# A change to a kernel

A Trainium2 kernel in Tile. Each change is traced through the code before it is run; then its result is given, and at the end why.

## The inputs

From the reference program:

~~~python
kernel_name = 'mk_conv_attn_hybrid_d4_conv_nchw256_880e36'
~~~

The reference program's inputs, by name, type and shape:

~~~text
x: float32 [2, 256, 48, 48]
L0_conv_ln_g: float32 [256]
L0_conv_ln_b: float32 [256]
L0_conv_pos_scale: float32 [1]
L0_conv_in_proj_w: float32 [1024, 256]
L0_conv_out_proj_w: float32 [256, 512]
L0_conv_conv_w_f: float32 [512, 4]
L0_conv_conv_b_f: float32 [512]
L0_conv_xproj_w_f: float32 [48, 512]
L0_conv_dtproj_w_f: float32 [512, 16]
L0_conv_dtproj_b_f: float32 [512]
L0_conv_A_log_f: float32 [512, 16]
L0_conv_D_f: float32 [512]
L0_conv_conv_w_b: float32 [512, 4]
L0_conv_conv_b_b: float32 [512]
L0_conv_xproj_w_b: float32 [48, 512]
L0_conv_dtproj_w_b: float32 [512, 16]
L0_conv_dtproj_b_b: float32 [512]
L0_conv_A_log_b: float32 [512, 16]
L0_conv_D_b: float32 [512]
L1_conv_Wqkv: float32 [256, 768]
L1_conv_bqkv: float32 [768]
L1_conv_dw_w: float32 [256, 1, 3, 3]
L1_conv_dw_b: float32 [256]
L1_conv_Wproj: float32 [256, 256]
L1_conv_bproj: float32 [256]
L1_conv_bn1_g: float32 [256]
L1_conv_bn1_b: float32 [256]
L1_conv_bn1_m: float32 [256]
L1_conv_bn1_v: float32 [256]
L1_conv_alpha1: float32 [1]
L1_conv_Wfc1: float32 [256, 2048]
L1_conv_bfc1: float32 [2048]
L1_conv_Wfc2: float32 [2048, 256]
L1_conv_bfc2: float32 [256]
L1_conv_bn2_g: float32 [256]
L1_conv_bn2_b: float32 [256]
L1_conv_bn2_m: float32 [256]
L1_conv_bn2_v: float32 [256]
L1_conv_alpha2: float32 [1]
L2_attn_W_embed: float32 [3, 768, 256]
L2_attn_b_embed: float32 [3, 768]
L2_attn_W_out: float32 [256, 768]
L2_attn_b_out: float32 [256]
L2_ffn_W_gat: float32 [256, 16]
L2_ffn_att_src: float32 [4, 4]
L2_ffn_att_dst: float32 [4, 4]
L2_ffn_b_gat: float32 [16]
L2_ffn_ln_gamma: float32 [16]
L2_ffn_ln_beta: float32 [16]
L2_ffn_W1: float32 [4, 256, 512]
L2_ffn_b1: float32 [4, 512]
L2_ffn_W2: float32 [4, 512, 256]
L2_ffn_b2: float32 [4, 256]
L2_ffn_edge_index: int32 [2, 1048576]
L3_attn_q_weight: float32 [256, 256]
L3_ffn_gate_w: float32 [256, 8]
L3_ffn_gate_b: float32 [8]
L3_ffn_w1: float32 [8, 256, 1024]
L3_ffn_b1: float32 [8, 1024]
L3_ffn_w2: float32 [8, 1024, 256]
L3_ffn_b2: float32 [8, 256]
~~~

## The kernel

This version passes the check below. Parts that the changes do not touch are left out, as marked.

~~~python
from contextlib import ExitStack
from itertools import chain, islice
import numpy as np
import concourse.bass as bass
import concourse.tile as tile
from concourse import bass_isa, mybir
from concourse._compat import with_exitstack
from concourse.masks import make_identity
F32 = mybir.dt.float32
I32 = mybir.dt.int32
BF16 = mybir.dt.bfloat16
AF = mybir.ActivationFunctionType
ALU = mybir.AluOpType
AX = mybir.AxisListType
PSUM = bass.MemoryType.PSUM
DRAM = bass.MemoryType.DRAM
P = 128
NB, C, HH, WW = 2, 256, 48, 48
L = HH * WW
T = NB * L
NT = T // P
W = 384
NCH = L // W
# ... lines 24 to 37 left out
class Env:
    def __init__(self, ctx, tc, p):
        nc = self.nc = tc.nc
        self.tc, self.p, self.n_pools = tc, p, 0
        const = ctx.enter_context(tc.tile_pool(name="const", bufs=1))
        self.const = const
        self.dram = ctx.enter_context(tc.tile_pool(name="dram", bufs=1, space=DRAM))
        self.vec = const.tile([P, _NV], F32, name="vec")
        nc.sync.dma_start(self.vec, p["vecs"])
        self.ident = const.tile([P, P], F32, name="ident")
        make_identity(nc, self.ident)
        self.mean_c = const.tile([P, P], F32, name="mean_c")
        nc.vector.memset(self.mean_c, 1.0 / C)
        self.eps = {}
        for e in (1e-5, 1e-6):
# ... lines 53 to 59 stand in the diff
            self.hmask = const.tile([P, P], F32, name="hmask")
            same_block(self, wp, self.hmask, 5, 32**-0.5)
        self.gn = const.tile([P, NB, 2, 2], F32, name="gn")
        self.st = const.tile([P, NB, 2, NCH, 6], F32, name="st")
        self.qc_d = self.dram.tile([P, NCH, 2, W], F32, name="qc_d")
        self.gm_d = self.dram.tile([3, 2, P, 2 * C], F32, name="gm_d")
        self.ub = const.tile([P, 3, 2, 2], F32, name="ub")
# ... lines 67 to 69 left out
    def v(self, name, a=0, n=None):
        off, w = _VOFF[name]
        n = w - a if n is None else n
        return self.vec[:, off + a : off + a + n]
def bc(ap, shape, axis):
    return ap.unsqueeze(axis).to_broadcast(shape)
def layernorm(E, wp, ps, src, dst, eps):
    nc = E.nc
    w = src.shape[2]
    half = wp.tile([P, w], F32, tag="ln_half", name="ln_half")
    nc.vector.tensor_tensor(half, src[:, 0, :], src[:, 1, :], ALU.add)
    yield
    mp = ps.tile([P, w], F32, tag="ln", name="ln_mean")
    nc.tensor.matmul(mp, lhsT=E.mean_c, rhs=half, start=True, stop=True)
    nc.vector.tensor_tensor(dst, src, bc(mp, [P, 2, w], 1), ALU.subtract)
# ... lines 85 to 89 left out
    vp = ps.tile([P, w], F32, tag="ln", name="ln_var")
    nc.tensor.matmul(vp, lhsT=E.mean_c, rhs=half, start=True, stop=True)
    rs = wp.tile([P, w], F32, tag="ln_rs", name="ln_rs")
    nc.scalar.activation(rs, vp, AF.Sqrt, bias=E.eps[eps])
    nc.vector.reciprocal(rs, rs)
    nc.vector.tensor_tensor(dst, dst, bc(rs, [P, 2, w], 1), ALU.mult)
    yield
# ... lines 97 to 107 stand in the diff
    mv = wp.tile([P, 2, 2], F32, tag="mv", name="mv")
    for k in range(2):
        nc.vector.bn_aggr(mv[:, k, :], E.st[:, b, k])
    pg = bank()
    nc.tensor.matmul(pg, lhsT=E.gmat, rhs=mv[:, :, 0], start=True, stop=True)
    nc.vector.tensor_copy(gm, pg)
    yield
    dv = wp.tile([P, 2], F32, tag="dv", name="dv")
    nc.vector.tensor_tensor(dv, mv[:, :, 0], gm, ALU.subtract)
    nc.vector.tensor_tensor(dv, dv, dv, ALU.mult)
    nc.vector.tensor_tensor(dv, dv, mv[:, :, 1], ALU.add)
    gv = bank()
    nc.tensor.matmul(gv, lhsT=E.gmat, rhs=dv, start=True, stop=True)
    nc.scalar.activation(gr, gv, AF.Sqrt, bias=E.eps[1e-5])
    yield
# ... lines 123 to 168 stand in the diff
        vp = hold()
        for k in range(2):
            nc.tensor.matmul(vp, lhsT=E.mean_c, rhs=sq[:, k, :], start=k == 0, stop=k == 1)
        rs = up.tile([P, 2 * C], F32, tag="rs", name="rs")[:, :W]
        nc.scalar.activation(rs, vp, AF.Sqrt, bias=E.eps[1e-5])
        for k in range(2):
            nc.scalar.activation(
                pos[:, k, :], pos[:, k, :], AF.Identity, bias=E.v("ln_b", k, 1), scale=E.v("pos_scale")
            )
        yield
        nc.vector.reciprocal(rs, rs)
        yield
        nc.vector.tensor_tensor(h, h, bc(rs, [P, 2, W], 1), ALU.mult)
        for k in range(2):
            nc.vector.scalar_tensor_tensor(
# ... lines 184 to 210 stand in the diff
    for s in "fb":
        w_x[s] = big.tile([P, DB, 48], F32, name=f"w_x{s}")
        nc.sync.dma_start(w_x[s], p[f"xproj_wT_{s}"].rearrange("(k p) m -> p k m", p=P))
        w_dt[s] = big.tile([16, 512], F32, name=f"w_dt{s}")
        nc.sync.dma_start(w_dt[s], p[f"dtproj_wT_{s}"])
        nega[s] = big.tile([P, DB * NS], F32, name=f"nega{s}")
        nc.scalar.activation(nega[s], E.v(f"A_log_{s}"), AF.Exp)
        nc.vector.tensor_scalar(nega[s], nega[s], -1.0, None, ALU.mult)
        w_d[s] = big.tile([P, DB, P], F32, name=f"w_d{s}")
        for d in range(DB):
# ... lines 221 to 237 stand in the diff
        nc.sync.dma_start(xw, xi_d[b][:, :, t0 + (0 if fwd else 3) : t0 + W + (3 if fwd else 6)])
        if (b, s) not in w_cv:
            w_cv[b, s] = taps(s)
        yield
        xs = wp.tile([P, DB, W], F32, tag="xs", name="xs")
        for d in range(DB):
            px = hold()
            for k in range(4):
                o = k if fwd else 3 - k
                nc.tensor.matmul(
# ... lines 248 to 258 stand in the diff
            nc.scalar.activation(y, y, AF.Silu)
        yield
        pj = hold()
        for d in range(DB):
# ... lines 263 to 275 stand in the diff
                pd, lhsT=w_dt[s][:, d * P : (d + 1) * P], rhs=pr[0:16, :], start=True, stop=True
            )
            nc.scalar.activation(ex[:, d, :], pd, AF.Abs, bias=E.v(f"dt_b_{s}", d, 1))
# ... lines 279 to 309 stand in the diff
            w_eo = []
            for k in range(3):
                rows = slice((z * 3 + k) * P, (z * 3 + k + 1) * P)
                t = up.tile([P, 2, W], F32, tag=("pos", "h", "sq")[k], name="w_eo")
                t = t.rearrange("p k w -> p (k w)")[:, : 2 * C]
                nc.sync.dma_start(t[:, 0:C], p["W_embed"][h, rows, :])
                nc.sync.dma_start(t[:, C:], p["W_outT"][rows, :])
                w_eo.append(t)
            yield
            pg = ps.tile([P, 2 * C], F32, tag="mm", name="pg")
            for k in range(3):
                nc.tensor.matmul(
                    pg, lhsT=w_eo[k][:, m * P : (m + 1) * P], rhs=w_eo[k], start=k == 0, stop=k == 2
                )
            if z == 0:
                part = up.tile([P, 2 * C], F32, tag="rs", name="part")
                nc.scalar.copy(part, pg)
            else:
                nc.vector.tensor_tensor(part, part, pg, ALU.add)
                nc.sync.dma_start(E.gm_d[h, m], part)
            yield
            pu = ps.tile([P, 2 * C], F32, tag="mm", name="pu")
# ... lines 332 to 345 left out
    def contexts():
        flat = w_in.rearrange("p k m -> p (k m)")
# ... lines 348 to 351 left out
        nc.scalar.activation(bkv, bkv, AF.Copy, scale=float(C))
        cx = up.tile([P, 2 * C], F32, tag="rs", name="cx")[:, :C]
        off = up.tile([P, 2], F32, tag="dv", name="off")
        nc.vector.tensor_tensor(off, E.gn[:, 0, 0], E.gn[:, 0, 1], ALU.mult)
        nc.vector.tensor_scalar(off, off, -1.0, None, ALU.mult)
# ... lines 357 to 365 stand in the diff
        for c in range(NCH):
            xn = normed(c)
            yield
            one_, two = (
                up.tile([P, 2, W], F32, tag=t, name="kv").rearrange("p k w -> p (k w)")
# ... lines 371 to 373 left out
            kv.append((one_[:, 2 * C :], two[:, 2 * C :]))
            for t in range(3):
                pk = ps.tile([P, 2 * C], F32, tag="mm", name="pk")
                for k in range(2):
                    nc.tensor.matmul(
                        pk, lhsT=xn[:, k, t * P : (t + 1) * P], rhs=wqkv[:, k, C:],
                        start=k == 0, stop=False,
                    )
                nc.tensor.matmul(pk, lhsT=E.mean_c[0:1, :], rhs=bkv, start=False, stop=True)
                nc.scalar.activation(kv[t][0], pk[:, :C], AF.Relu)
                nc.scalar.copy(kv[t][1], pk[:, C:])
                yield
            pc = ps.tile([P, C], F32, tag="mm", name="pc")
# ... lines 387 to 394 left out
            else:
                nc.vector.tensor_tensor(cx, cx, pc, ALU.add)
            yield
        cx = cx.rearrange("p (m w) -> p m w", m=2)
        nc.vector.tensor_tensor(cx, cx, bc(E.hmask, [P, 2, P], 1), ALU.mult)
        for c in range(NCH):
            xn = normed(c)
            yield
            q = up.tile([P, 2, W], F32, tag="h", name="q")
            for m in range(2):
                pq = hold()
                for k in range(2):
                    nc.tensor.matmul(
                        pq, lhsT=wqkv[:, k, m * P : (m + 1) * P], rhs=xn[:, k, :],
                        start=k == 0, stop=k == 1,
                    )
                nc.scalar.activation(q[:, m, :], pq, AF.Relu, bias=E.v("bq", m, 1))
                yield
            qc = up.tile([P, 2, W], F32, tag="sq", name="qc")
            for m in range(2):
                pi = hold()
                nc.tensor.matmul(pi, lhsT=cx[:, m, :], rhs=q[:, m, :], start=True, stop=True)
                nc.scalar.copy(qc[:, m, :], pi)
# ... lines 418 to 529 stand in the diff
    nc.gpsimd.iota(row, pattern=[[0, P]], base=0, channel_multiplier=1)
    nc.vector.tensor_single_scalar(row, row, bits, ALU.logical_shift_right)
    col = wp.tile([P, P], I32, tag="sb_col", name="sb_col")
    nc.gpsimd.iota(col, pattern=[[1, P]], base=0, channel_multiplier=0)
    nc.vector.tensor_single_scalar(col, col, bits, ALU.logical_shift_right)
    nc.vector.tensor_tensor(out, row, col, ALU.is_equal)
    nc.vector.tensor_scalar(out, out, value, None, ALU.mult)
def normalize_piece(E, wp, ps, c, eps=1e-5):
    cs = slice(c * W, (c + 1) * W)
    yield from layernorm(E, wp, ps, E.xres[:, :, cs], E.xn[:, :, cs], eps)
@with_exitstack
def layer1(ctx, E, edges):
    nc, tc, p = E.nc, E.tc, E.p
    NTB = L // P
    big = ctx.enter_context(tc.tile_pool(name="l1big", bufs=1))
    wp = ctx.enter_context(tc.tile_pool(name="l1w", bufs=2))
    gp = ctx.enter_context(tc.tile_pool(name="l1edge", bufs=1))
    lw = ctx.enter_context(tc.tile_pool(name="l1ln", bufs=1))
    wqkv = big.tile([P, 2, 768], F32, name="wqkv")
# ... lines 549 to 554 stand in the diff
    for j in "12":
        sc[j] = big.tile([P, 2], F32, name=f"sc{j}")
        of[j] = big.tile([P, 2], F32, name=f"of{j}")
        nc.scalar.activation(sc[j], E.v(f"bn{j}_v"), AF.Sqrt, bias=E.eps[1e-5])
# ... lines 559 to 561 left out
        nc.vector.tensor_tensor(of[j], E.v(f"bn{j}_b"), of[j], ALU.subtract)
        nc.vector.tensor_scalar(sc[j], sc[j], E.v(f"alpha{j}"), None, ALU.add)
    img = big.tile([P, 2, HH + 2, WW + 2], F32, name="img")
# ... lines 565 to 567 left out
    ps = ctx.enter_context(tc.tile_pool(name="l1ps", bufs=3, space=PSUM))
    pso = ctx.enter_context(tc.tile_pool(name="l1po", bufs=2, space=PSUM))
    psc = ctx.enter_context(tc.tile_pool(name="l1cx", bufs=1, space=PSUM))
    psn = ctx.enter_context(tc.tile_pool(name="l1pn", bufs=1, space=PSUM))
    n_list = 0
    def group_norm(b, c, n):
        ts = slice(b * L + c * W, b * L + (c + n) * W)
# ... lines 575 to 587 left out
    run(group_stats(E, wp, lambda: ps.tile([P, 2], F32, tag="mm", name="pg"), 1))
# ... lines 589 to 597 left out
        pk = ps.tile([P, 512], F32, tag="mm", name="pk")
# ... lines 599 to 620 left out
    for b in range(NB):
        xb = E.xres[:, :, b * L : (b + 1) * L]
        xn = E.xn[:, :, b * L : (b + 1) * L]
# ... lines 624 to 626 left out
                pq = ps.tile([P, W], F32, tag="mm", name="pq")
# ... lines 628 to 634 left out
                pi = ps.tile([P, W], F32, tag="mm", name="pi")
# ... lines 636 to 656 left out
        def project(c, dw):
            cs = slice(c * W, (c + 1) * W)
            t1 = wp.tile([P, 2, W], F32, tag="t1", name="t1")
            for m in range(2):
                pp = ps.tile([P, W], F32, tag="mm", name="pp")
# ... lines 662 to 674 left out
        def mlp(c, t1, midway, norm):
            def up(g):
# ... lines 677 to 679 left out
                    pf = ps.tile([P, W], F32, tag="mm", name="pf")
# ... lines 681 to 687 left out
            po = [pso.tile([P, W], F32, tag="po", name=f"po{m}") for m in range(2)]
            ready = up(0)
            for g in range(16 // FG):
                hid = ready
                if g + 1 < 16 // FG:
                    ready = up(g + 1)
# ... lines 694 to 711 left out
            cs = slice(c * W, (c + 1) * W)
# ... lines 713 to 717 left out
        for c in range(NCH):
# ... lines 719 to 725 left out
            norm = normalize_piece(E, lw, psn, b * NCH + c - 1) if b * NCH + c else iter(())
# ... lines 727 to 733 left out
def layer2_attn(ctx, E):
    nc, tc, p = E.nc, E.tc, E.p
    NH = 3
    S = L // NH
    ST, HW2 = S // P, S // 2
    scale = C**-0.5
    big = ctx.enter_context(tc.tile_pool(name="l2big", bufs=1))
    xn = E.xn
# ... lines 742 to 746 left out
    wp = ctx.enter_context(tc.tile_pool(name="l2w", bufs=2))
    ps = ctx.enter_context(tc.tile_pool(name="l2ps", bufs=3, space=PSUM))
    pss = ctx.enter_context(tc.tile_pool(name="l2pss", bufs=2, space=PSUM))
    psn = ctx.enter_context(tc.tile_pool(name="l2psn", bufs=1, space=PSUM))
# ... lines 751 to 755 left out
                pq = ps.tile([P, HW2], F32, tag="mm", name="pq")
# ... lines 757 to 765 left out
    for b in range(NB):
# ... lines 767 to 770 left out
            tp = ps.tile([P, C], F32, tag="mm", name="tp")
# ... lines 772 to 774 left out
        for h in range(NH):
# ... lines 776 to 778 left out
            for t in range(ST):
# ... lines 780 to 790 left out
                pr = wp.tile([P, S], F32, tag="pr", name="pr")
                sm = wp.tile([P, 1], F32, tag="sm", name="sm")
                nc.scalar.activation(
                    pr.rearrange("p (g w) -> p g w", g=2), sp[:, :, :HW2], AF.Exp,
                    bias=mx, scale=scale, accum_out=sm,
# ... lines 796 to 801 left out
                    tp = ps.tile([P, 3, P], F32, tag="mm", name="tp")
# ... lines 803 to 811 left out
            for m in range(2):
                for g in range(2):
                    gs = slice(g * HW2, (g + 1) * HW2)
                    po = ps.tile([P, HW2], F32, tag="mm", name="po")
                    for n in range(ST):
                        nc.tensor.matmul(
                            po, lhsT=xv[:, n, m * P : (m + 1) * P], rhs=pT[:, n, gs],
# ... lines 819 to 821 left out
            for m in range(2):
                for g in range(2):
                    o = t0 + h * S + g * HW2
                    py = ps.tile([P, HW2], F32, tag="mm", name="py")
# ... lines 826 to 834 left out
                    xr = E.xres[:, m, o : o + HW2]
                    nc.gpsimd.tensor_tensor(xr, xr, y, ALU.add)
LOW = -1e30
class Edges:
    NL, SLOT, FIRST, NO = 16, 64, 16, 64
    GROUPS = 32
    FLAG = 0x10000000
    def __init__(self, ctx, E):
# ... lines 843 to 845 left out
        keep = ctx.enter_context(tc.tile_pool(name="gkept", bufs=1))
# ... lines 847 to 849 left out
        self.left = keep.tile([P, self.NL], F32, name="left")
# ... lines 851 to 858 left out
    def sort_list(self, E, wp, j):
# ... lines 860 to 862 left out
        src, dst = (p["g_edge_index"][r].rearrange("(q f) -> q f", q=P) for r in range(2))
# ... lines 864 to 887 left out
    def sort_rest(self, E, wp):
        nc = E.nc
        NL, SLOT, FIRST, EP = self.NL, self.SLOT, self.FIRST, self.EP
# ... lines 891 to 914 left out
    def count_last(self, E):
# ... lines 916 to 919 left out
        with (
            tc.tile_pool(name="gcnt", bufs=1) as wp,
            tc.tile_pool(name="gcntps", bufs=1, space=PSUM) as ps,
# ... lines 923 to 953 left out
def target_maxima(E, edges, t_src, taken, best):
    nc, tc = E.nc, E.tc
    H, F = 4, t_src.shape[1]
# ... lines 957 to 960 left out
        tc.tile_pool(name="gmax", bufs=1) as wp,
        tc.tile_pool(name="gmaxps", bufs=2, space=PSUM) as ps,
# ... lines 963 to 977 left out
                    key = wp.tile([P, 1], F32, tag="key", name="key")
# ... lines 979 to 1012 left out
def add_edges(E, pools, keys, t_src, t_dst, lo_row, hi_row, fp, beside=None):
# ... lines 1014 to 1029 left out
    got = []
# ... lines 1031 to 1088 left out
        with tc.tile_pool(name="gnode", bufs=1) as wp:
# ... lines 1090 to 1097 left out
            st = wp.tile([P, NT, F], F32, name="st")
# ... lines 1099 to 1219 left out
        with tc.tile_pool(name="gsc", bufs=1) as wp:
# ... lines 1221 to 1270 left out
def layer2_ffn(ctx, E, edges):
# ... lines 1272 to 1274 left out
    big = ctx.enter_context(tc.tile_pool(name="l2fbig", bufs=1))
    xn = E.xn
# ... lines 1277 to 1288 left out
    wp = ctx.enter_context(tc.tile_pool(name="l2fw", bufs=2))
    ps = ctx.enter_context(tc.tile_pool(name="l2fps", bufs=2, space=PSUM))
    pso = ctx.enter_context(tc.tile_pool(name="l2fpo", bufs=1, space=PSUM))
    with (
        tc.tile_pool(name="l2fln", bufs=2) as lw,
        tc.tile_pool(name="l2fpl", bufs=2, space=PSUM) as psl,
# ... lines 1295 to 1301 left out
            ph = ps.tile([P, W], F32, tag="mm", name="ph")
# ... lines 1303 to 1330 left out
    for _ in pieces(BESIDE, EARLY):
# ... lines 1332 to 1348 left out
        xr = E.xres[:, :, c * W : (c + 1) * W]
# ... lines 1350 to 1354 left out
    def later(c, norms):
        gT = weights(c)
        po = [pso.tile([P, W], F32, tag=f"po{m}", name=f"po{m}") for m in range(2)]
# ... lines 1358 to 1372 left out
        for m in range(2):
            xr = E.xres[:, m, c * W : (c + 1) * W]
            nc.vector.tensor_tensor(xr, xr, po[m], ALU.add)
    n_late = T // W - EARLY
    joined = 0
    for i in range(n_late):
        done = [EARLY + i - 1] if i else []
# ... lines 1380 to 1386 left out
class Gate:
    NX, CAP, JT, TG = 8, 720, 6, 3
# ... lines 1389 to 1393 left out
        self.wp = wp
# ... lines 1395 to 1424 left out
        self.before = wp.tile([P, NX], F32, name="before")
# ... lines 1426 to 1430 left out
        gp = ps.tile([P, self.NX], F32, tag="ln", name="gp")
        nc.tensor.matmul(gp, lhsT=self.ones, rhs=self.both, start=True, stop=True)
        nc.vector.tensor_copy(self.gsum, gp)
    def take(self, E, c, lw, psl):
        nc = E.nc
        TG, NX = self.TG, self.NX
        xtok = lw.tile([P, TG, C], F32, tag="gate_x", name="gate_x")
        raw = lw.tile([P, TG, NX], F32, tag="gate_raw", name="gate_raw")
        st = lw.tile([P, TG, 6], F32, tag="gate_st", name="gate_st")
# ... lines 1440 to 1471 left out
    def place(self, E, a, b, ps):
# ... lines 1473 to 1480 left out
            def tile(shape, dtype, name, tag=None, bufs=None):
                if shape[1] != n:
                    return self.wp.tile(shape, dtype, tag=tag, name=name, bufs=bufs)
                most = [shape[0], NT // NB] + list(shape[2:])
                return self.wp.tile(most, dtype, tag=tag, name=name)[:, :n]
        pb = wp.tile(full, F32, tag="pb", name="pb")
# ... lines 1487 to 1500 left out
        run = wp.tile(full, F32, tag="run", name="run")
# ... lines 1502 to 1546 left out
        tb = ps.tile([JP, 2, NJ], F32, tag="ln", name="tb")
# ... lines 1548 to 1564 left out
def layer3_attn(E, gate, psl):
    nc, tc, p = E.nc, E.tc, E.p
    MT = L // P
    xn = E.xn
    with (
        tc.tile_pool(name="l3big", bufs=1) as big,
        tc.tile_pool(name="l3w", bufs=3) as wp,
        tc.tile_pool(name="l3tok", bufs=2) as tok,
        tc.tile_pool(name="l3lw", bufs=2) as lw,
        tc.tile_pool(name="l3ln1", bufs=1) as ln1,
        tc.tile_pool(name="l3ps", bufs=2, space=PSUM) as ps,
        tc.tile_pool(name="l3po", bufs=3, space=PSUM) as pso,
    ):
# ... lines 1578 to 1583 left out
        for b in range(NB):
# ... lines 1585 to 1587 left out
                tp = ps.tile([P, C], F32, tag="mm", name="tp")
# ... lines 1589 to 1595 left out
                    pq = ps.tile([P, W], F32, tag="mm", name="pq")
# ... lines 1597 to 1602 left out
            for c in range(NCH):
                po = [pso.tile([P, W], F32, tag="po", name=f"po{m}") for m in range(2)]
                for i in range(MT):
                    sp = ps.tile([P, W], F32, tag="mm", name="sp")
# ... lines 1607 to 1613 left out
                    at = wp.tile([P, W], F32, tag="at", name="at")
# ... lines 1615 to 1620 left out
                for m in range(2):
                    xr = E.xres[:, m, t0 + c * W : t0 + (c + 1) * W]
# ... lines 1623 to 1631 left out
def layer3(ctx, E):
# ... lines 1633 to 1637 left out
    keep = ctx.enter_context(tc.tile_pool(name="l3keep", bufs=1))
# ... lines 1639 to 1655 left out
    ready = weights(0)
    with (
        tc.tile_pool(name="l3gate", bufs=1) as gp,
        tc.tile_pool(name="l3ln", bufs=1, space=PSUM) as psl,
# ... lines 1660 to 1664 left out
    with (
        tc.tile_pool(name="l3x", bufs=2) as wp,
        tc.tile_pool(name="l3xps", bufs=2, space=PSUM) as ps,
    ):
# ... lines 1669 to 1691 left out
        for e in range(NX):
            w1, w2, b2 = ready
            if e + 1 < NX:
                ready = weights(e + 1)
# ... lines 1696 to 1716 left out
                    py = ps.tile([JP, C], F32, tag="py", name="py")
# ... lines 1718 to 1744 left out
    TG = gate.TG
    with (
        tc.tile_pool(name="l3y", bufs=4) as wp,
        tc.tile_pool(name="l3yps", bufs=3, space=PSUM) as ps,
    ):
        for c in range(NT // TG):
            yt = wp.tile([P, TG, C], F32, tag="yt", name="yt")
            nc.sync.dma_start(
                yt, y_tok[c * W : (c + 1) * W, :].rearrange("(i p) d -> p i d", p=P)
            )
            for k in range(2):
                yp = ps.tile([P, W], F32, tag="yp", name="yp")
                for i in range(TG):
                    nc.tensor.transpose(
                        yp[:, i * P : (i + 1) * P], yt[:, i, k * P : (k + 1) * P], E.ident
                    )
                xr = E.xres[:, k, c * W : (c + 1) * W]
                nc.vector.tensor_tensor(xr, xr, yp, ALU.add)
def store_out(E):
    out = E.p["out"].rearrange("b (k p) n -> p b k n", p=P)
    for b in range(NB):
        for c in range(NCH):
            E.nc.sync.dma_start(
                out[:, b, :, c * W : (c + 1) * W],
                E.xres[:, :, b * L + c * W : b * L + (c + 1) * W],
            )
@with_exitstack
# ... lines 1772 to 1778 stand in the diff
            layer1(E, edges)
            with tc.tile_pool(name="gedge", bufs=1) as wp:
                edges.sort_rest(E, wp)
# ... lines 1782 to 1788 stand in the diff
    inv = f(1.0) / np.power(f(10000.0), np.arange(0, C, 2, dtype=f) / f(C))
    s = inv.astype(f)[:, None] * np.arange(L, dtype=f)[None, :]
    return np.concatenate([np.sin(s), np.cos(s)], axis=0).astype(f)
def lay_out(i):
# ... lines 1793 to 1796 left out
    def one(a):
        return np.broadcast_to(np.asarray(a).reshape(1, 1), (P, 1))
    l0, l1 = "L0_conv_", "L1_conv_"
    v = {
        "pos_scale": one(i[l0 + "pos_scale"]), "ln_g": cols(i[l0 + "ln_g"]), "ln_b": cols(i[l0 + "ln_b"]),
        "bq": cols(np.asarray(i[l1 + "bqkv"])[:C]), "dw_w": cols(np.asarray(i[l1 + "dw_w"]).reshape(C, 9)),
        "alpha1": one(i[l1 + "alpha1"]), "alpha2": one(i[l1 + "alpha2"]),
# ... lines 1804 to 1807 left out
    for s in "fb":
        for n, src in (("conv_w", "conv_w"), ("conv_b", "conv_b"), ("dt_b", "dtproj_b"), ("A_log", "A_log"), ("D", "D")):
# ... lines 1810 to 1844 left out
~~~

## The check

Each version is built for the chip and then run in the instruction-level simulator with its race detector on. The run must end, and the outputs must be finite and agree with the reference within bounds. A version can fail by a data race, a semaphore race, a deadlock, NaN or inf, wrong values, a read of memory that it has not written, or a refusal by the build. The simulator fills memory that was never written with NaN and refuses most reads of bytes that still belong to an earlier tile. Tile gives a tile its slot at its first write; tiles of one tag take their slots in the order in which the code first writes them, while other ready work may be reordered; a deadlock over slots is found when the kernel is built.

## Change 1, to the kernel above

~~~diff
--- before.py
+++ after.py
@@ -53,7 +53,7 @@
             t = const.tile([P, 1], F32, name=f"eps{len(self.eps)}")
             nc.vector.memset(t, e)
             self.eps[e] = t
-        self.xres = const.tile([P, 2, T], F32, name="xres")
+        self.x1_d = [self.dram.tile([P, 2, L], F32, name=f"x1_d{b}") for b in range(NB)]
         self.gmat = const.tile([P, P], F32, name="gmat")
         with tc.tile_pool(name="envw", bufs=1) as wp:
             same_block(self, wp, self.gmat, 3, 1.0 / 8)
@@ -97,11 +97,6 @@
 def run(steps):
     for _ in steps:
         pass
-def piece_stats(E, b, c):
-    for k in range(2):
-        at = b * L + c * W
-        E.nc.vector.bn_stats(E.st[:, b, k, c, :], E.xres[:, k, at : at + W])
-        yield
 def group_stats(E, wp, bank, b):
     nc = E.nc
     gm, gr = E.gn[:, b, 0], E.gn[:, b, 1]
@@ -123,46 +118,49 @@
     nc.vector.reciprocal(gr, gr)
     yield
 def load_x(E, b, c):
-    xin = E.p["x"].rearrange("b (k p) n -> p b k n", p=P)
-    E.nc.sync.dma_start(
-        E.xres[:, :, b * L + c * W : b * L + (c + 1) * W], xin[:, b, :, c * W : (c + 1) * W]
-    )
+    cs = slice(c * W, (c + 1) * W)
+    E.nc.sync.dma_start(E.xres[:, :, b * L + c * W : b * L + (c + 1) * W], E.x1_d[b][:, :, cs])
 @with_exitstack
 def layer0(ctx, E):
     nc, tc, p = E.nc, E.tc, E.p
-    NS, DB = 16, 4
-    GN = 4
-    GP = ((1, 3), (2,))
-    LAG = 4
+    NS, DB, TB = 16, 4, 3
+    TILES = NS * DB
+    D = DB * P
+    EXP_AHEAD, DB_AHEAD, POOL_LAG, DVE_LAG = 4, 2, 8, 2
     big = ctx.enter_context(tc.tile_pool(name="l0big", bufs=1))
     dr = ctx.enter_context(tc.tile_pool(name="l0d", bufs=2, space=DRAM))
     wp = ctx.enter_context(tc.tile_pool(name="l0w", bufs=2))
     up = ctx.enter_context(tc.tile_pool(name="l0u", bufs=1))
-    psh = ctx.enter_context(tc.tile_pool(name="l0ps_h", bufs=4, space=PSUM))
+    psd = ctx.enter_context(tc.tile_pool(name="l0ps_d", bufs=3, space=PSUM))
     ps = ctx.enter_context(tc.tile_pool(name="l0ps_s", bufs=2, space=PSUM))
     psy = ctx.enter_context(tc.tile_pool(name="l0ps_y", bufs=1, space=PSUM))
-    load_x(E, 0, 0)
+    xin = p["x"].rearrange("b (k p) n -> p b k n", p=P)
     w_in = big.tile([P, 2, 1024], F32, name="w_in")
-    nc.sync.dma_start(w_in, p["in_proj_wT"].rearrange("(k p) m -> p k m", p=P))
     xi_d, z_d, yf_d = [], [], []
     edge = up.tile([P, DB, 3], F32, name="edge")
     nc.vector.memset(edge, 0.0)
     for b in range(NB):
         xi_d.append(E.dram.tile([P, DB, L + 6], F32, name=f"xi_d{b}"))
-        z_d.append(E.dram.tile([P, NCH, DB, W], F32, name=f"z_d{b}"))
-        yf_d.append(E.dram.tile([P, NCH, DB, W], F32, name=f"yf_d{b}"))
+        z_d.append(E.dram.tile([P, NCH, TB, D], F32, name=f"z_d{b}"))
+        yf_d.append(E.dram.tile([P, NCH, TB, D], F32, name=f"yf_d{b}"))
+    scanning = False
+    def bank():
+        pool, tag = (ps, "mm") if scanning else (psd, "db")
+        return pool.tile([P, D], F32, tag=tag, name="mm")
     def hold():
-        pool, tag = (ps, "mm") if scanning else (psh, "hs")
-        return pool.tile([P, 512], F32, tag=tag, name="mm")[:, :W]
+        return bank()[:, :W]
     def project_in(b, c):
-        src = E.xres[:, :, b * L + c * W : b * L + (c + 1) * W]
+        h = up.tile([P, 2, W], F32, tag="h", name="h")
+        nc.sync.dma_start(h, xin[:, b, :, c * W : (c + 1) * W])
         pos = up.tile([P, 2, W], F32, tag="pos", name="pos")
         nc.sync.dma_start(pos, p["pos"].rearrange("(k p) n -> p k n", p=P)[:, :, c * W : (c + 1) * W])
-        h = up.tile([P, 2, W], F32, tag="h", name="h")
+        if (b, c) == (0, 0):
+            nc.sync.dma_start(w_in, p["in_proj_wT"].rearrange("(k p) m -> p k m", p=P))
+        yield
         mp = hold()
         for k in range(2):
-            nc.tensor.matmul(mp, lhsT=E.mean_c, rhs=src[:, k, :], start=k == 0, stop=k == 1)
-        nc.vector.tensor_tensor(h, src, bc(mp, [P, 2, W], 1), ALU.subtract)
+            nc.tensor.matmul(mp, lhsT=E.mean_c, rhs=h[:, k, :], start=k == 0, stop=k == 1)
+        nc.vector.tensor_tensor(h, h, bc(mp, [P, 2, W], 1), ALU.subtract)
         sq = up.tile([P, 2, W], F32, tag="sq", name="sq")
         nc.scalar.activation(sq, h, AF.Square)
         yield
@@ -184,27 +182,31 @@
                 h[:, k, :], h[:, k, :], E.v("ln_g", k, 1), pos[:, k, :], ALU.mult, ALU.add
             )
         yield
-        for m in range(2 * DB):
+        for m in range(DB):
             px = hold()
             for k in range(2):
                 nc.tensor.matmul(
                     px, lhsT=w_in[:, k, m * P : (m + 1) * P], rhs=h[:, k, :],
                     start=k == 0, stop=k == 1,
                 )
-            xz = wp.tile([P, W], F32, tag="xz", name="xz")
+            xz = wp.tile([P, D], F32, tag="xz", name="xz")[:, :W]
             nc.scalar.copy(xz, px)
-            if m < DB:
-                nc.sync.dma_start(xi_d[b][:, m, 3 + c * W : 3 + (c + 1) * W], xz)
-            else:
-                nc.sync.dma_start(z_d[b][:, c, m - DB], xz)
+            nc.sync.dma_start(xi_d[b][:, m, 3 + c * W : 3 + (c + 1) * W], xz)
             yield
-    scanning = False
+        for j in range(TB):
+            pz = bank()
+            for k in range(2):
+                nc.tensor.matmul(
+                    pz, lhsT=h[:, k, j * P : (j + 1) * P], rhs=w_in[:, k, D:],
+                    start=k == 0, stop=k == 1,
+                )
+            xz = wp.tile([P, D], F32, tag="xz", name="xz")
+            nc.scalar.copy(xz, pz)
+            nc.sync.dma_start(z_d[b][:, c, j], xz)
+            yield
     first = project_in(0, 0)
     next(first)
     for b in range(NB):
-        for c in range(NCH):
-            if (b, c) != (0, 0):
-                load_x(E, b, c)
         nc.sync.dma_start(xi_d[b][:, :, 0:3], edge)
         nc.sync.dma_start(xi_d[b][:, :, L + 3 : L + 6], edge)
     w_x, w_dt, nega, w_d = {}, {}, {}, {}
@@ -221,17 +223,16 @@
             nc.vector.tensor_scalar(w_d[s][:, d, :], E.ident, E.v(f"D_{s}", d, 1), None, ALU.mult)
     w_out = big.tile([P, DB, C], F32, name="w_out")
     nc.sync.dma_start(w_out, p["out_proj_wT"].rearrange("(k p) m -> p k m", p=P))
-    one = big.tile([P, 2], F32, name="one")
-    nc.vector.memset(one[:, 0:1], 1.0)
-    nc.vector.memset(one[:, 1:2], -1.0)
-    state = big.tile([P, DB, NS], F32, name="state")
+    one = big.tile([P, 1], F32, name="one")
+    nc.vector.memset(one, 1.0)
+    state = big.tile([P, NS, DB], F32, name="state")
     w_cv = {}
     def taps(s):
         t = up.tile([P, DB * 4, P], F32, tag="w_cv", name="w_cv")
         for j in range(DB * 4):
             nc.scalar.activation(t[:, j, :], E.ident, AF.Copy, scale=E.v(f"conv_w_{s}", j, 1))
         return t
-    def prepare(b, s, c, got):
+    def prepare(b, s, step, c, got):
         fwd = s == "f"
         t0 = c * W
         xw = up.tile([P, DB, W + 3], F32, tag="xw", name="xw")
@@ -248,11 +249,13 @@
                     px, lhsT=w_cv[b, s][:, d * 4 + k, :], rhs=xw[:, d, o : o + W],
                     start=k == 0, stop=k == 3,
                 )
-            nc.scalar.activation(xs[:, d, :], px, AF.Identity, bias=E.v(f"conv_b_{s}", d, 1))
-            if d == 0:
-                y = wp.tile([P, DB, W], F32, tag="y", name="y")
+                if k == 1:
+                    yield
+            if d == DB - 1:
+                y = wp.tile([P, TB, D], F32, tag="y", name="y")
                 if not fwd:
                     nc.sync.dma_start(y, z_d[b][:, c])
+            nc.scalar.activation(xs[:, d, :], px, AF.Identity, bias=E.v(f"conv_b_{s}", d, 1))
             yield
         nc.scalar.activation(xs, xs, AF.Silu)
         if not fwd:
@@ -263,13 +266,17 @@
             nc.tensor.matmul(
                 pj[:48, :], lhsT=w_x[s][:, d, :], rhs=xs[:, d, :], start=d == 0, stop=d == DB - 1
             )
+            if d == 1:
+                yield
         pr = wp.tile([48, W], F32, tag="pr", name="pr")
         nc.scalar.copy(pr, pj[:48, :])
-        bcd = dr.tile([48, W], F32, tag="bcd", name="bcd")
-        nc.sync.dma_start(bcd[16:48, :], pr[16:48, :])
+        bcd = dr.tile([NS, W], F32, tag="bcd", name="bcd")
+        nc.sync.dma_start(bcd, pr[32:48, :])
+        got.append(dict(b=b, s=s, step=step, c=c, fwd=fwd, xs=xs, y=y, bcd=bcd))
         yield
         dt = wp.tile([P, DB, W], F32, tag="dt", name="dt")
         ex = up.tile([P, DB, W], F32, tag="ex", name="ex")
+        bt = wp.tile([P, TB, 48], F32, tag="bt", name="bt")
         for d in range(DB):
             pd = hold()
             nc.tensor.matmul(
@@ -279,31 +286,61 @@
             nc.scalar.activation(dt[:, d, :], pd, AF.Relu, bias=E.v(f"dt_b_{s}", d, 1))
             yield
         nc.scalar.activation(ex, ex, AF.Exp, scale=-1.0)
-        dtu = wp.tile([P, DB, W], F32, tag="dtu", name="dtu")
+        pb = bank()
+        for j in range(TB):
+            nc.tensor.transpose(pb[:, j * 48 : (j + 1) * 48], pr[:, j * P : (j + 1) * P], E.ident[0:48, 0:48])
+        nc.vector.tensor_copy(bt.rearrange("p j n -> p (j n)"), pb[:, : TB * 48])
+        yield
+        u = up.tile([P, DB, W], F32, tag="u", name="u")
         ln = up.tile([P, DB, W], F32, tag="ln", name="ln")
-        nc.scalar.activation(dtu, ex, AF.Identity, bias=one[:, 0:1])
+        nc.scalar.activation(u, ex, AF.Identity, bias=one)
+        nc.scalar.activation(ln, u, AF.Ln)
+        nc.vector.scalar_tensor_tensor(u, u, -1.0, ex, ALU.add, ALU.subtract)
         yield
-        nc.scalar.activation(ln, dtu, AF.Ln)
-        nc.scalar.activation(dtu, dtu, AF.Identity, bias=one[:, 1:2])
+        nc.vector.tensor_tensor(dt, dt, ln, ALU.add)
         yield
-        nc.vector.tensor_tensor(ex, ex, dtu, ALU.subtract)
-        nc.vector.tensor_tensor(dt, dt, ln, ALU.add)
-        nc.vector.tensor_tensor(dt, dt, ex, ALU.add)
+        nc.vector.tensor_tensor(dt, dt, u, ALU.subtract)
+        dtu = up.tile([P, DB, W], F32, tag="ex", name="dtu")
+        nc.gpsimd.tensor_tensor(dtu, dt, xs, ALU.mult)
         yield
-        nc.gpsimd.tensor_tensor(dtu, dt, xs, ALU.mult)
-        got.extend((b, s, c, xs, y, dt, dtu, bcd))
         yield
-    def project_out(b, c, y):
+        yield
+        dtt = wp.tile([P, TB, D], F32, tag="dtt", name="dtt")
+        for j in range(TB):
+            pt = bank()
+            for d in range(DB):
+                nc.tensor.transpose(pt[:, d * P : (d + 1) * P], dtu[:, d, j * P : (j + 1) * P], E.ident)
+            nc.scalar.copy(dtt[:, j, :], pt)
+            yield
+        got[-1].update(dt=dt, dtt=dtt, bt=bt)
+        yield
+    N_PREPARE = 27
+    def project_out(b, c, yt):
+        xo = up.tile([P, 2, W], F32, tag="xo", name="xo")
+        nc.sync.dma_start(xo, xin[:, b, :, c * W : (c + 1) * W])
+        g = up.tile([P, DB, W], F32, tag="u", name="g")
+        for j in range(TB):
+            pg = bank()
+            for d in range(DB):
+                nc.tensor.transpose(pg[:, d * P : (d + 1) * P], yt[:, j, d * P : (d + 1) * P], E.ident)
+            nc.scalar.copy(g[:, :, j * P : (j + 1) * P], pg.rearrange("p (d t) -> p d t", d=DB))
+            yield
         for m in range(2):
             po = hold()
             for d in range(DB):
                 nc.tensor.matmul(
-                    po, lhsT=w_out[:, d, m * P : (m + 1) * P], rhs=y[:, d, :],
+                    po, lhsT=w_out[:, d, m * P : (m + 1) * P], rhs=g[:, d, :],
                     start=d == 0, stop=d == DB - 1,
                 )
-            xr = E.xres[:, m, b * L + c * W : b * L + (c + 1) * W]
-            nc.vector.tensor_tensor(xr, xr, po, ALU.add)
+                if d == 1:
+                    yield
+            nc.vector.tensor_tensor(xo[:, m, :], xo[:, m, :], po, ALU.add)
             yield
+        for k in range(2):
+            nc.vector.bn_stats(E.st[:, b, k, c, :], xo[:, k, :])
+        nc.sync.dma_start(E.x1_d[b][:, :, c * W : (c + 1) * W], xo)
+        yield
+    N_OUT = 8
     def head_products():
         DT, D = 6, 768
         for h, m, z in [(h, m, z) for h in range(3) for m in range(2) for z in range(2)]:
@@ -357,9 +394,10 @@
         yield
         def normed(c):
             xn = up.tile([P, 2, W], F32, tag="pos", name="xn0")
+            nc.sync.dma_start(xn, E.x1_d[0][:, :, c * W : (c + 1) * W])
             for k in range(2):
                 nc.scalar.activation(
-                    xn[:, k, :], E.xres[:, k, c * W : (c + 1) * W], AF.Identity,
+                    xn[:, k, :], xn[:, k, :], AF.Identity,
                     bias=off[:, k : k + 1], scale=E.gn[:, 0, 1, k : k + 1],
                 )
             return xn
@@ -418,112 +456,170 @@
                 if m:
                     nc.sync.dma_start(E.qc_d[:, c], qc)
                 yield
-    def scan(step, beside, b, s, c, xs, y, dt, dtu, bcd):
-        fwd = s == "f"
-        yp = [None] * DB
-        if not fwd:
-            yf = up.tile([P, DB, W], F32, tag="ln", name="yf")
-            nc.sync.dma_start(yf, yf_d[b][:, c])
-        slot, done = 0, [0] * len(beside)
-        waiting, summed = [], [0] * DB
-        def add_state(d, hc):
-            summed[d] += 1
-            nc.tensor.matmul(yp[d], lhsT=E.ident, rhs=hc, start=False, stop=summed[d] == NS)
-            if summed[d] == NS:
-                if fwd:
-                    nc.scalar.copy(y[:, d, :], yp[d])
-                else:
-                    nc.vector.tensor_tensor(y[:, d, :], yp[d], y[:, d, :], ALU.mult)
-        at = 0
-        for d0, g in [(d0, g) for d0 in range(0, DB, 2) for g in range(NS // GN)]:
-            bb = wp.tile([P, GN, W], F32, tag="bb", name="bb")
-            nc.sync.dma_start(bb, bcd[16 + g * GN : 16 + (g + 1) * GN, :].partition_broadcast(P))
-            cc = wp.tile([P, GN, W], F32, tag="cc", name="cc")
-            nc.sync.dma_start(cc, bcd[32 + g * GN : 32 + (g + 1) * GN, :].partition_broadcast(P))
-            for d in (d0, d0 + 1):
-                db = wp.tile([P, GN, W], F32, tag="db", name="db")
-                nc.gpsimd.tensor_tensor(db, bc(dtu[:, d, :], [P, GN, W], 1), bb, ALU.mult)
-                if g == 0:
-                    while waiting and waiting[0][1] < d0:
-                        add_state(*waiting.pop(0)[1:])
-                    yp[d] = psy.tile([P, W], F32, tag=f"y{d % 2}", name=f"yp{d}")
-                    nc.tensor.matmul(
-                        yp[d], lhsT=w_d[s][:, d, :], rhs=xs[:, d, :], start=True, stop=False
-                    )
-                    if not fwd:
-                        nc.tensor.matmul(
-                            yp[d], lhsT=E.ident, rhs=yf[:, d, :], start=False, stop=False
-                        )
-                for j in range(GN):
-                    n = g * GN + j
-                    on_pool = j in GP[(g + d) % 2]
-                    hs = psh.tile([P, 512], F32, tag="hs", name="hs")[:, :W]
-                    nc.scalar.activation(
-                        hs, dt[:, d, :], AF.Exp, scale=nega[s][:, d * NS + n : d * NS + n + 1]
-                    )
-                    to = wp.tile([P, W], F32, tag="ho", name="ho", bufs=4) if on_pool else hs
-                    init = 0.0 if step == 0 else state[:, d, n : n + 1]
-                    if fwd:
-                        nc.vector.tensor_tensor_scan(to, hs, db[:, j], init, ALU.mult, ALU.add)
-                        last = to[:, W - 1 : W]
-                    else:
-                        nc.vector.tensor_tensor_scan(
-                            to[:, ::-1], hs[:, ::-1], db[:, j, ::-1], init, ALU.mult, ALU.add
-                        )
-                        last = to[:, 0:1]
-                    hc = wp.tile([P, W], F32, tag="hcp" if on_pool else "hc", name="hc", bufs=4)
-                    (nc.gpsimd if on_pool else nc.vector).tensor_tensor(hc, to, cc[:, j, :], ALU.mult)
-                    if step < NCH - 1:
-                        nc.scalar.copy(state[:, d, n : n + 1], last)
-                    while waiting and waiting[0][0] + LAG <= at:
-                        add_state(*waiting.pop(0)[1:])
-                    if on_pool:
-                        waiting.append((at, d, hc))
-                    else:
-                        add_state(d, hc)
-                    at += 1
-                    if j % 2:
-                        slot += 1
-                        for i, (steps, n_steps, end) in enumerate(beside):
-                            while done[i] * end < n_steps * slot and next(steps, beside) is not beside:
-                                done[i] += 1
-        for _, d, hc in waiting:
-            add_state(d, hc)
-        if fwd:
-            nc.sync.dma_start(yf_d[b][:, c], y)
-        for steps, _, _ in beside:
-            for _ in steps:
-                pass
     order = [
         (b, s, i, i if s == "f" else NCH - 1 - i) for b in range(NB) for s in "fb" for i in range(NCH)
     ]
     for steps in (first, project_in(0, 1)):
-        for _ in steps:
-            pass
-    ready = []
-    for _ in prepare(0, "f", 0, ready):
-        pass
+        run(steps)
+    made = []
+    run(prepare(*order[0], made))
     scanning = True
     pieces = [(0, c) for c in range(2, NCH)] + [(1, c) for c in range(NCH)]
-    after = None
     heads = chain(head_products(), contexts())
     n_late = -(-(36 + 1 + 2 * 5 * NCH) // (len(order) - 1 - len(pieces)))
-    for i, (b, s, step, c) in enumerate(order):
-        now, ready = ready, []
-        beside = [(after, 4, 8)] if after else []
+    last = len(order) * TILES
+    dbt, dbs, hes, ccs = {}, {}, {}, {}
+    later = []
+    def at_piece(k):
+        return made[k // TILES], k % TILES // DB, k % DB
+    def fetch_c(q):
+        if q * 4 * DB < last:
+            pc, n, _ = at_piece(q * 4 * DB)
+            ccs[q] = wp.tile([P, 4, W], F32, tag="cc", name="cc")
+            nc.sync.dma_start(ccs[q], pc["bcd"][n : n + 4, :].partition_broadcast(P))
+    def scale_b(g, j):
+        if g * DB < last:
+            pc, n, _ = at_piece(g * DB)
+            if j == 0:
+                dbt[g] = wp.tile([P, TB, D], F32, tag="dbt", name="dbt", bufs=3)
+            nc.gpsimd.tensor_scalar(
+                dbt[g][:, j, :], pc["dtt"][:, j, :], pc["bt"][:, j, 16 + n : 17 + n], None, ALU.mult
+            )
+    def decay(k):
+        if k < last:
+            pc, n, d = at_piece(k)
+            hes[k] = wp.tile([P, W], F32, tag="he", name="he", bufs=6)
+            nc.scalar.activation(
+                hes[k], pc["dt"][:, d, :], AF.Exp, scale=nega[pc["s"]][:, d * NS + n : d * NS + n + 1]
+            )
+    def turn_b(k):
+        if k < last:
+            d = k % DB
+            dbs[k] = psd.tile([P, D], F32, tag="db", name="db")[:, :W]
+            for j in range(TB):
+                nc.tensor.transpose(
+                    dbs[k][:, j * P : (j + 1) * P], dbt[k // DB][:, j, d * P : (d + 1) * P], E.ident
+                )
+    def begin(pc):
+        pc["yt"] = [psy.tile([P, D], F32, tag=f"y{j}", name=f"y{j}") for j in range(TB)]
+        pc["left"] = TILES
+        for j in range(TB):
+            if not pc["fwd"]:
+                nc.tensor.matmul(
+                    pc["yt"][j], lhsT=E.ident, rhs=pc["yf"][:, j, :], start=True, stop=False,
+                    skip_group_check=True,
+                )
+            for d in range(DB):
+                nc.tensor.matmul(
+                    pc["yt"][j][:, d * P : (d + 1) * P], lhsT=pc["xs"][:, d, j * P : (j + 1) * P],
+                    rhs=w_d[pc["s"]][:, d, :], start=pc["fwd"] and d == 0, stop=False,
+                    skip_group_check=True,
+                )
+    def add_state(pc, d, hc):
+        pc["left"] -= 1
+        for j in range(TB):
+            nc.tensor.matmul(
+                pc["yt"][j][:, d * P : (d + 1) * P], lhsT=hc[:, j * P : (j + 1) * P], rhs=E.ident,
+                is_transpose=True, start=False, stop=pc["left"] == 0, skip_group_check=True,
+            )
+    def end(pc):
+        assert pc["left"] == 0
+        y = pc["y"]
+        for j in range(TB):
+            if pc["fwd"]:
+                nc.scalar.copy(y[:, j, :], pc["yt"][j])
+            else:
+                nc.vector.tensor_tensor(y[:, j, :], pc["yt"][j], y[:, j, :], ALU.mult)
+        if pc["fwd"]:
+            nc.sync.dma_start(yf_d[pc["b"]][:, pc["c"]], y)
+    fetch_c(0)
+    for j in range(TB):
+        scale_b(0, j)
+    for k in range(EXP_AHEAD):
+        decay(k)
+    for j in range(TB):
+        scale_b(1, j)
+    for k in range(DB_AHEAD):
+        turn_b(k)
+    after = None
+    for i in range(len(order)):
+        pc = made[i]
+        b, s, step, c = order[i]
+        fwd = pc["fwd"]
+        k0 = i * TILES
+        if not fwd:
+            pc["yf"] = up.tile([P, TB, D], F32, tag="ln", name="yf")
+            nc.sync.dma_start(pc["yf"], yf_d[b][:, c])
+        later.append((k0 + 6, begin, (pc,)))
+        beside = []
+        if after:
+            beside.append([after, N_OUT, 6, 26, 0])
         if i + 1 < len(order):
-            nb, s2, _, c2 = order[i + 1]
-            beside.append((prepare(nb, s2, c2, ready), 15, 25))
+            beside.append([prepare(*order[i + 1], made), N_PREPARE, 0, 53, 0])
         if i < len(pieces):
-            beside.append((project_in(*pieces[i]), 12, 32))
-        elif len(pieces) <= i < len(order) - 1:
-            beside.append((islice(heads, n_late), n_late, 32))
+            beside.append([project_in(*pieces[i]), 12, 0, 62, 0])
+        elif i < len(order) - 1:
+            beside.append([islice(heads, n_late), n_late, 0, 62, 0])
         if (b, s, step) == (1, "f", 1):
-            beside.append((group_stats(E, up, lambda: hold()[:, 0:2], 0), 3, 20))
-        scan(step, beside, *now)
-        after = chain(project_out(b, c, now[4]), piece_stats(E, b, c)) if s == "b" else None
-    for _ in after:
-        pass
+            beside.append([group_stats(E, up, lambda: hold()[:, 0:2], 0), 3, 0, 40, 0])
+        for n in range(NS):
+            g = i * NS + n
+            on_pool = n % 4 != 3
+            if n % 4 == 0:
+                fetch_c(g // 4 + 1)
+            cc = ccs[g // 4][:, n % 4, :]
+            for d in range(DB):
+                k = g * DB + d
+                decay(k + EXP_AHEAD)
+                turn_b(k + DB_AHEAD)
+                if d < TB:
+                    scale_b(g + 2, d)
+                db, he = dbs.pop(k), hes.pop(k)
+                if on_pool:
+                    if d % 2 == 0:
+                        ho = wp.tile([P, 2, W], F32, tag="ho", name="ho", bufs=4)
+                    to = ho[:, d % 2, :]
+                else:
+                    to = db
+                init = 0.0 if step == 0 else state[:, n, d : d + 1]
+                if fwd:
+                    nc.vector.tensor_tensor_scan(to, he, db, init, ALU.mult, ALU.add)
+                else:
+                    nc.vector.tensor_tensor_scan(
+                        to[:, ::-1], he[:, ::-1], db[:, ::-1], init, ALU.mult, ALU.add
+                    )
+                end_at = W - 1 if fwd else 0
+                if on_pool:
+                    if d % 2:
+                        hc = wp.tile([P, 2, W], F32, tag="hcp", name="hcp", bufs=6)
+                        nc.gpsimd.tensor_tensor(hc, ho, bc(cc, [P, 2, W], 1), ALU.mult)
+                        if step < NCH - 1:
+                            nc.scalar.copy(state[:, n, d - 1 : d + 1], ho[:, :, end_at])
+                        for e in range(2):
+                            later.append((k + POOL_LAG + e, add_state, (pc, d - 1 + e, hc[:, e, :])))
+                else:
+                    hc = wp.tile([P, W], F32, tag="hc", name="hc", bufs=4)
+                    nc.vector.tensor_tensor(hc, to, cc, ALU.mult)
+                    if step < NCH - 1:
+                        nc.scalar.copy(state[:, n, d : d + 1], to[:, end_at : end_at + 1])
+                    later.append((k + DVE_LAG, add_state, (pc, d, hc)))
+                later.sort(key=lambda e: e[0])
+                while later and later[0][0] <= k:
+                    _, fn, args = later.pop(0)
+                    fn(*args)
+                slot = k - k0 + 1
+                for e in beside:
+                    steps, n_steps, s0, s1, _ = e
+                    while e[4] * (s1 - s0) < n_steps * (slot - s0) and next(steps, e) is not e:
+                        e[4] += 1
+        for e in beside:
+            run(e[0])
+        later.append((k0 + TILES + 5, end, (pc,)))
+        after = project_out(b, c, pc["y"]) if s == "b" else None
+    later.sort(key=lambda e: e[0])
+    for _, fn, args in later:
+        fn(*args)
+    run(after)
 def same_block(E, wp, out, bits, value):
     nc = E.nc
     row = wp.tile([P, P], I32, tag="sb_row", name="sb_row")
@@ -549,6 +645,8 @@
     nc.sync.dma_start(wqkv, p["Wqkv"].rearrange("(k p) m -> p k m", p=P))
     bkv = big.tile([P, 512], F32, name="bkv")
     nc.sync.dma_start(bkv, p["bqkv"][C:].partition_broadcast(P))
+    for b, c in [(1, c) for c in range(1, NCH)] + [(0, c) for c in range(NCH)]:
+        load_x(E, b, c)
     wproj = big.tile([P, 2, C], F32, name="wproj")
     nc.sync.dma_start(wproj, p["Wproj"].rearrange("(k p) m -> p k m", p=P))
     sc, of = {}, {}
@@ -1772,7 +1870,9 @@
 def hybrid_kernel(ctx: ExitStack, tc: tile.TileContext, p: dict):
     E = Env(ctx, tc, p)
     layer0(E)
-    with tc.tile_pool(name="norm", bufs=1) as pool:
+    with tc.tile_pool(name="resid", bufs=1) as held, tc.tile_pool(name="norm", bufs=1) as pool:
+        E.xres = held.tile([P, 2, T], F32, name="xres")
+        load_x(E, 1, 0)
         E.xn = pool.tile([P, 2, T], F32, name="xn")
         with ExitStack() as kept:
             edges = Edges(kept, E)
@@ -1782,7 +1882,7 @@
                 layer2_attn(E)
             layer2_ffn(E, edges)
         layer3(E)
-    store_out(E)
+        store_out(E)
 def _pos_table():
     import numpy as np
     f = np.float32
~~~

### Trace

1. The hunks, in order.
   - Env: `xres` leaves `const`; two DRAM tiles `x1_d` [P,2,L] appear.
   - `piece_stats` is removed, and `load_x` now reads `x1_d`.
   - layer0 pools: PSUM becomes `psd` 3, `ps` 2, `psy` with tags y0..y2. `z_d` and `yf_d` become [P,NCH,3,512].
   - `project_in`: x is loaded into tag `h`, and z is made token-major.
   - `prepare`: `bcd` holds only C; new tiles are `bt`, `u` and `dtt`; `dtu` takes tag `ex`.
   - `project_out`: transposes into `g` (tag `u`), then `xo`, `bn_stats`, and a store to `x1_d`.
   - `normed` reads `x1_d[0]`.
   - `scan` is replaced by one pipelined loop with a `later` list, tags `dbt`, `he`, `ho`, `hcp`, `hc`, `cc`, and `begin`/`end`.
   - layer1 and `hybrid_kernel`: reloads of `xres` in a new pool, with `store_out` inside it.

2. Space. PSUM: 3 + 2 + 3 tiles of 512 fp32 are 8 banks of 2 KiB, which is exactly the size the Trainium skill's PSUM page gives.
   SBUF in layer0, as a difference:
   - `wp` old: 2·(1536+4·6144+1536+3·6144) + 12·1536 = 110,592.
   - `wp` new: 2·(2048+3·6144+1536+576+2·6144) + 18432 + 9216 + 12288 + 18432 + 6144 = 134,272, so +23,680.
   - `up`: `u` 6144 and `xo` 3072, so +9216.
   - `const`: −36,864. `one`: 0, since SBUF is padded to 32 B.
   
   The net is −3,968 B, so layer0 does not outgrow the passing version.

3. `project_in` yields 1 (loads), 1 (sq), 1 (pos), 1 (reciprocal), 1 (scale), 4 and 3, which is 12 and matches the constant. z is `lhsT=h[:, k, 128 tokens]`, `rhs=w_in[:, k, 512:]`, output [128,512], one bank. `w_in` is loaded before the first yield. Closed.

4. `prepare` yields: 1, then 8 for the convolution, 1, 1 (pj), 1, 4, 1, 1, 1, 3, 3, 1 = 26. `N_PREPARE` is 27, so the 27th `next` finds the end. By slot 53 the `update(dt, dtt, bt)` has run. The first need in the next piece is `scale_b(g + 2, 0)` at n = 14, slot 57; `fetch_c` at slot 49 needs only `bcd`, appended at the 12th `next`, near slot 21. In `bt`, columns 16..31 are B; `bcd` is `pr[32:48]`, so C row n is row n. Closed.

5. softplus: `u = (u - 1) - ex`, then `dt - u`, equals the old `+ ex - (u - 1)`. `dtu` in tag `ex` is first written after the last read of `ex` by `scalar_tensor_tensor`. Its GpSimd operands `dt` and `xs` are in SBUF. Closed.

6. Ring depths.
   - `db`: at k the live tiles are k, k+1, k+2, three of 3.
   - `he`: k..k+4, five of 6.
   - `dbt`: g, g+1, g+2, three of 3; `turn_b` last reads `dbt[g]` at d = 1 of group g, and `dbt[g+3]` starts in group g+1.
   - `hcp`: a pair made at k is used up at k+9; at k+8 five are live of 6.
   - `hc`: three of 4. `cc`: two of 2.
   
   Could `ps` with 2 slots deadlock when `project_out` and `prepare` both hold a tile over a yield? Both are open in slots 14..15 and 20..21. `project_in` takes steps at slots 11, 16 and 21; its step at 21 uses no bank, and at slot 16 `prepare` closes first. The heads step at 16 and 24. No third tile is demanded there.

7. Accumulation in `yt`. Forward: `start=pc["fwd"] and d == 0` clears the bank's bits, then d = 1..3 find clear bits and overwrite. Backward: the `yf` matmul covers 512 columns with `start=True`. `add_state` uses `is_transpose=True, start=False` on fp32. The Trainium skill's PSUM page says that transposes of 1- or 2-byte elements never accumulate; it reports that an fp32 transpose sets the bit, but does not say outright that it adds. This stays a small risk.

8. Order of `later`. For piece i at k0: the last pool product of piece i−1 is made at k0−5 and its second add has key k0−5+8+1 = k0+4. The last DVE add has key k0−1+2 = k0+1. `end` of i−1 has key (k0−64)+64+5 = k0+5, `begin` of i has k0+6, and the first add of i is at k0+9. The y banks are therefore used in the right order. `project_out` starts at slot 7, which is k0+6, after `end`. Closed for y.

9. `end` now runs inside the following piece. Which readers of its outputs moved with it? It emits `nc.sync.dma_start(yf_d[pc["b"]][:, pc["c"]], y)`. The reader is `nc.sync.dma_start(pc["yf"], yf_d[b][:, c])`, emitted at the top of iteration i when `not fwd`, before the n loop.
   - `order` gives i = 5: (0,"f",5,c=5), and i = 6: (0,"b",0,c=NCH−1−0=5).
   - Piece 5's `end` has key 5·64+64+5 = 389. Iteration 6 starts at k0 = 384.
   - The pop condition is `later[0][0] <= k`; at the end of iteration 5, k = 383, so `end` is still queued.
   - Iteration 6 emits the load of `yf_d[0][:, 5]` first. The only store to that slice follows at k = 389.

10. Can Tile repair this? It draws dependencies from program order, so it sees a read followed by a write and makes the write wait for the read. No earlier write to `yf_d[0][:, 5]` exists: `yf_d` is a fresh DRAM tile, and pieces 0..4 stored only c = 0..4. The old code stored at the end of `scan`, before the next `scan` loaded `yf`. The load therefore reads never-written bytes on every schedule.

11. Other trips: i = 7 reads c = 4, stored by `end(4)` at k = 325, long before. So only the turn is hit, at i = 6 and again at i = 18 (batch 1, c = 5, `end(17)` at key 1157 against k0 = 1152). The unwritten data enters `begin` as `rhs=pc["yf"]` and would carry NaN into all of yt.

12. `project_out`: 3+4+1 yields = 8, done by slot 26; `g` frees tag `u` before `prepare` writes it at slot 34. `contexts` starts at i = 14, after the last `x1_d[0]` store at i = 12 and `group_stats` at i = 13. `y`: the tile for i+1 is first written at slot 16 or later, after the reads of i−1 at slots 7..12. Closed.

13. `xres`: `load_x(E, 1, 0)` plus the eleven reloads in layer1 cover all 12 pieces before `group_norm` is defined, and `store_out` sits inside the `resid` pool. Closed.

14. Weighing: the certain fault is the load of `yf_d[0][:, 5]` five steps before its store is emitted. It does not depend on scheduling and comes before any effect on outputs. The fp32 transpose accumulation is only a possibility. The forecast is a read of memory never written; the same fault could instead be reported as the NaN it carries.

Verdict before the run: it reads memory that it has not written, or goes out of bounds (chance of passing: 4 in 100).

### Result

The version produced NaN or inf.

~~~text
NonfiniteError: yf_d0_127 has 196608 nan elements, 100%
~~~

## Trying a fix

Steps 9 to 11 found this fault: `yf_d0_127` is likely `yf_d[0]`, and 196608 = 128 · 3 · 512 is one piece, slice c = 5, all NaN. The load must follow `end` at `k0 + 5`; `begin` at `k0 + 6` does.

~~~diff
--- before.py
+++ after.py
@@ -502,4 +502,7 @@
                 )
     def begin(pc):
+        if not pc["fwd"]:
+            pc["yf"] = up.tile([P, TB, D], F32, tag="ln", name="yf")
+            nc.sync.dma_start(pc["yf"], yf_d[pc["b"]][:, pc["c"]])
         pc["yt"] = [psy.tile([P, D], F32, tag=f"y{j}", name=f"y{j}") for j in range(TB)]
         pc["left"] = TILES
@@ -548,7 +551,4 @@
         fwd = pc["fwd"]
         k0 = i * TILES
-        if not fwd:
-            pc["yf"] = up.tile([P, TB, D], F32, tag="ln", name="yf")
-            nc.sync.dma_start(pc["yf"], yf_d[b][:, c])
         later.append((k0 + 6, begin, (pc,)))
         beside = []
~~~

At both turns the store by `end` now precedes the load, so Tile makes the load wait. Tag `ln` stays in order: `prepare` for the next piece first writes its `ln` near slot 37, after `begin` has read `yf`. No space is added. What remains is a fault hidden so far, chiefly whether the fp32 transposes in `add_state` accumulate, and the left-out lines of `contexts`. Chance of passing: 80 in 100.

The patched version passed the check.

The pass confirms that both turns now store before they load, and that the fp32 adds are accepted; it was not run on a chip. It cures the fault but gives up the load's early issue at k0 in the ten other backward pieces. "The load must follow `end`" holds at `step == 0`; queueing it there at `k0 + 5` behind `end` would do. "near slot 37" is slot 34.

## Why change 1 failed

The rule comes from the code and Tile: dependencies follow the order in which instructions are emitted, so a load emitted before the only store of its slice is never made to wait for it. Before the change, `scan` stored `yf_d` at its own end, ahead of the next `scan`'s load.

A chip (not run) would be harmed: the load fetches whatever DRAM held, not the forward result.

The trace in hindsight. Steps 9 and 10 decided it: load at 384, store at 389. Step 14 ranked the unwritten read first and its NaN second, and the NaN is what was reported. The counts 26 and 12, the net −3,968 B and the keys 325, 389 and 1157 recount. The patched version keeps the fp32 `is_transpose=True, start=False` adds doubted in step 7, so the check accepts them; on a chip that stays open (not run). Step 12's start of `contexts` at i = 14 rests partly on left-out lines of the heads.

To carry over. When a software pipeline defers a piece's store into the next piece, compare the emission index of each deferred store with that of the first load of the same slice. Check above all the turn, where the reversed pass first reads what the forward pass produced last.
